# A change to a kernel

A Trainium2 kernel in raw Bass. Each change is traced through the code before it is run; then its result is given, and at the end why.

## The inputs

From the reference program:

~~~python
kernel_name = 'mk_adj_resnorm_d4_adj_r2_d7a6da'
~~~

The reference program's inputs, by name, type and shape:

~~~text
x: float32 [128, 64, 256]
adj: float32 [128, 64, 64]
nodemask: bool [128, 64]
L0_gnn_W_qkv: float32 [256, 1536]
L0_gnn_W_out: float32 [512, 256]
L0_gnn_b_out: float32 [256]
L1_gnn_W: float32 [256, 512]
L2_gnn_W1: float32 [512, 256]
L2_gnn_b1: float32 [512]
L2_gnn_gamma: float32 [512]
L2_gnn_beta: float32 [512]
L2_gnn_W2: float32 [256, 512]
L2_gnn_b2: float32 [256]
L3_gnn_Wqk: float32 [256, 256]
L3_gnn_bqk: float32 [256]
L3_gnn_Wl: float32 [256, 256]
L3_gnn_bl: float32 [256]
L3_gnn_Wr: float32 [256, 256]
L3_gnn_Wd: float32 [256, 1]
L3_gnn_bd: float32 [256]
~~~

## The kernel

This version passes the check below. Parts that the changes do not touch are left out, as marked.

~~~python
from contextlib import ExitStack
import concourse.bass as bass
from concourse import mybir
ALU = mybir.AluOpType
ACT = mybir.ActivationFunctionType
AX = mybir.AxisListType
F32 = mybir.dt.float32
F32R = mybir.dt.float32r
BF16 = mybir.dt.bfloat16
U8 = mybir.dt.uint8
P = 128
N = 64
D = 256
B = 128
H = 8
DH = 64
HID = 512
T = 4
GRP = B * N // (T * P)
TOK = T * P
C = D // P
HP = H // 2
HC = HID // P
NBIAS = 2 * D
EPS_LN = 1e-5
MIX = 0.33
BIG = 2.0 ** 120
PE_ORDER = [
# ... lines 29 to 39 left out
ACT_ORDER = [
# ... lines 41 to 51 left out
DVE_ORDER = [
# ... lines 53 to 63 left out
POOL_ORDER = [
# ... lines 65 to 69 left out
ORDERS = {"pe": PE_ORDER, "act": ACT_ORDER, "dve": DVE_ORDER, "pool": POOL_ORDER}
SCHEDULE = PE_ORDER
FILLS = {"graph_a": ["ht"], "graph_b": ["cnt"], "graph_c": ["sym"], "graph_m": ["meanT"], "graph_d": ["gT"],
# ... lines 73 to 76 left out
OFFSET = {"N": 0, "A": 1, "B": 2, "D": 3}
SEQ = [[] for _ in range(8)]
PLACE = {}
# ... lines 80 to 86 left out
READ_OUT = {
# ... lines 88 to 93 left out
PER = {
# ... lines 95 to 112 left out
def graph_layers(nc, x, x_t, adj, adj_row0, mask_rows, wqkv, w_out, b_out, w_mean_t, w1_t, b1_c, gamma_c, beta_c, w2_t, b2,
                 wqk_t, bqk_c, wl_t, bl, wr_t, wd_r, bd_r, ident_c, ones3_c, mrow_c, out):
    with ExitStack() as ctx:
        def sb(name, shape, dt=F32):
            return ctx.enter_context(nc.sbuf_tensor(name, shape, dt))
        def split(name, shape):
            return [sb(name + "_hi", shape, F32R), sb(name + "_lo", shape, F32R)]
        def part(pair, *at):
            return [p[at] for p in pair]
        wq = split("wq", [P, C, H * DH])
# ... lines 123 to 125 left out
        wm = split("wm", [P, 2 * C, D])
        w1 = split("w1", [P, C, HID])
        w2 = split("w2", [P, HC, D + 2])
        wqk = split("wqk", [P, C, D])
# ... lines 130 to 146 left out
        row0p = sb("row0p", [P, T * GRP, 3], BF16)
# ... lines 148 to 174 left out
        hT0 = sb("hT0", [P, T, P])
# ... lines 176 to 183 left out
        dn = sb("dn", [P, T])
        gmat = hT0
        gT = meanT
        def low_half(ap):
            return ap.rearrange("p t n -> p (t n)")[:, 0:T * P // 2].bitcast(BF16).rearrange("p (t n) -> p t n", t=T)
# ... lines 189 to 212 left out
        def lent(ap, n, m):
            return ap.rearrange("p (c n) -> p c n", n=m)[:, 0:n, :]
        def flat(ap):
            return ap.rearrange("p t n -> p (t n)")
        raw_q, raw_k, raw_v = r[:, 0:2, :], r[:, 2:4, :], lent(flat(xl[1][:, :, :]), C, HID)
        raw_o, raw_m, raw_1 = xl[2][:, :, :], yw[:, :, :], lent(flat(xl[0][:, :, :]), C, HID)
        raw_2, raw_lr = lent(flat(raw_q), HC, D), lent(flat(raw_k), HC, D)
        raw_qk = lent(flat(hT0[:, :, :]), C, D)
        b2row = flat(bhT[0:1, :, :])
        onesq = meanT[:, 1, :]
        onesf, row0 = meanT[:, 2, :], meanT[:, 3, 0:T * GRP]
        rem = [flat(xl[1][0:1, 0:2, :]), flat(xl[1][0:1, 2:4, :])]
        bank = [ctx.enter_context(nc.psum_tensor(f"bank{i}", [P, 512], F32)) for i in range(8)]
        SEM = {n: ctx.enter_context(nc.semaphore(n)) for n in PER}
        full = [ctx.enter_context(nc.semaphore(f"bank{i}_full")) for i in range(8)]
        weights_in = ctx.enter_context(nc.semaphore("weights_in"))
        qkv_in = [ctx.enter_context(nc.semaphore(f"{n}_weights_in")) for n in "qkv"]
        wo_in = ctx.enter_context(nc.semaphore("wo_in"))
        bias_in = ctx.enter_context(nc.semaphore("bias_in"))
        t_full = ctx.enter_context(nc.semaphore("t_full"))
        w2_scaled = ctx.enter_context(nc.semaphore("w2_scaled"))
        ones_ready = ctx.enter_context(nc.semaphore("ones_ready"))
        weights_ready = ctx.enter_context(nc.semaphore("weights_ready"))
        early_in = ctx.enter_context(nc.semaphore("early_in"))
        zero_ready = ctx.enter_context(nc.semaphore("zero_ready"))
        parted = ctx.enter_context(nc.semaphore("parted"))
        setup_dve = ctx.enter_context(nc.semaphore("setup_dve"))
        def count(sem, g, k, back=0):
            n = g * PER[sem] + (k - back * PER[sem])
            return (zero_ready, 6) if isinstance(n, int) and n <= 0 else (SEM[sem], n)
        def apart(eng, g):
            if not isinstance(g, int):
                eng.sem_inc(parted, 1)
        def unit(k):
            return prob[:, k - k % 2:k - k % 2 + 2, :, k % 2, :]
        def rows_of(ap):
            return ap.rearrange("p t h n -> p (t h) n")
        def bank_of(fill, i):
            return bank[PLACE[(fill, i)][0]]
        def filled(fill, i, g, back=0):
            b, at = PLACE[(fill, i)]
            own = SEQ[b][at][2]
            ahead = [own - off + (at >= k) for k, (_, _, off) in enumerate(SEQ[b])]
            if not isinstance(g, int):
                return full[b], g * len(ahead) + (sum(ahead) - back * len(ahead))
            if g < back:
                return zero_ready, 6
            return full[b], sum(min(max(g - back + x, 0), GRP) for x in ahead)
        def emptied(fill, i, g):
            b, at = PLACE[(fill, i)]
            own, back = SEQ[b][at][2], 0
            while True:
                at, back = (at - 1, back) if at else (len(SEQ[b]) - 1, back + 1)
                f, j, off = SEQ[b][at]
                if not isinstance(g, int) or 0 <= g + own - off - back < GRP:
                    break
                if g + own - back < 0:
                    return zero_ready, 6
            back += off - own
            if f in ("s_even", "s_odd"):
                return count("shift_ready", g, 2 * j + 1 + (f == "s_odd"), back)
            return count(READ_OUT[f], g, j + 1, back)
        def now_full(ins, fill, i):
            ins.then_inc(full[PLACE[(fill, i)][0]], 1)
        def rounds(eng, body):
            body(0, None, None, None)
            body(1, 0, None, None)
            body(2, 1, 0, None)
            body(3, 2, 1, 0)
            with eng.Fori(2, GRP - 2) as g:
                body(g + 2, g + 1, g, g - 1)
            body(None, GRP - 1, GRP - 2, GRP - 3)
            body(None, None, GRP - 1, GRP - 2)
            body(None, None, None, GRP - 1)
        def run(order, steps, n, a, b, d):
            group = {"N": n, "A": a, "B": b, "D": d}
            for stream, name, i in order:
                if group[stream] is not None and name in steps:
                    steps[name](group[stream], i)
        x_g = x.rearrange("(g t h) n d -> g (h n) t d", t=T, h=2)
# ... lines 293 to 299 left out
        def _(sp):
# ... lines 301 to 303 left out
            def load(n, a, b):
# ... lines 305 to 316 left out
                if b is not None:
                    sp.wait_ge(*count("meanT_ready", b, 1, 1))
                    if isinstance(b, int) and b == 0:
                        sp.wait_ge(zero_ready, 2)
                    for h in range(2):
                        sp.dma_start(adjB[h * N:(h + 1) * N, :, h * N:(h + 1) * N],
                                     adj_h[b, h]).then_inc(SEM["adjB_in"], 16)
            def last(d):
                sp.wait_ge(*count("sT_ready", d, 1, 1))
                for h in range(2):
                    sp.dma_start(adjC[h * N:(h + 1) * N, :, h * N:(h + 1) * N], adj_h[d, h]).then_inc(SEM["adjC_in"], 16)
            def store(d):
                for i in range(2):
                    sp.wait_ge(*count("x4_ready", d, i + 1))
                    sp.dma_start(out_g[d][:, 2 * i:2 * i + 2, :], xl[3][:, 2 * i:2 * i + 2, :]).then_inc(SEM["out_done"], 16)
            load(0, None, None)
            def matrix(dst, src):
                sp.dma_start(dst, src.rearrange("(c k) n -> k c n", k=P)).then_inc(weights_in, 16)
            for i, w in enumerate((raw_q, raw_k, raw_v)):
                sp.dma_start(w, wqkv[i].rearrange("(c k) n -> k c n", k=P)).then_inc(qkv_in[i], 16)
            sp.dma_start(raw_o, w_out.rearrange("(c k) n -> k c n", k=P)).then_inc(wo_in, 16)
            load(1, 0, None)
            matrix(raw_1, w1_t)
            sp.wait_ge(weights_ready, 1)
            matrix(raw_2, w2_t)
            matrix(raw_m, w_mean_t)
            matrix(raw_qk, wqk_t)
            sp.wait_ge(weights_ready, 2)
            matrix(raw_lr[:, 0:C, :], wl_t)
            matrix(raw_lr[:, C:2 * C, :], wr_t)
            sp.dma_start(bqk[:, :], bqk_c).then_inc(weights_in, 16)
            sp.dma_start(row0, adj_row0).then_inc(weights_in, 16)
            load(2, 1, 0)
            last(0)
# ... lines 351 to 363 left out
            store(GRP - 1)
            sp.wait_ge(*count("out_done", GRP - 1, 32))
        @block.gpsimd
        def _(pool):
            pool.memset(adjB[:, :, :], 0.0).then_inc(zero_ready, 1)
            pool.memset(adjC[:, :, :], 0.0).then_inc(zero_ready, 1)
            pool.memset(onesq[:, :], 1.0).then_inc(ones_ready, 1)
            pool.memset(negh[:, :], -0.5).then_inc(zero_ready, 1)
            pool.memset(bias3[:, :], 0.0).then_inc(zero_ready, 1)
            pool.memset(onescol[:, :], 1.0).then_inc(zero_ready, 1)
            pool.memset(one[:, :], 1.0).then_inc(zero_ready, 1)
            pool.wait_ge(zero_ready, 6)
            def residual(g, i):
                if isinstance(g, int) and g == 0:
                    pool.wait_ge(bias_in, 16 * 8)
                pool.wait_ge(*count("x_in", g, 16))
                pool.tensor_tensor(xin[:, :, :], xin[:, :, :],
                                   bout[:, :].rearrange("p (a d) -> p a d", a=1).broadcast_to([P, T, D]),
                                   ALU.add).then_inc(SEM["xb_ready"], 1)
            def inv_root(g, layer, name, lo, hi, k):
                pool.wait_ge(*count(f"mv{name}", g, hi))
                n = str(layer)
                apart(pool, g)
                pool.tensor_scalar(var[layer][:, lo:hi], mv[layer][:, lo:hi, 1], EPS_LN, None,
                                   ALU.add).then_inc(SEM[f"var{n}"], 1)
                pool.wait_ge(*count(f"var{n}", g, k + 1))
                pool.tensor_tensor(rstd[layer][:, lo:hi], var[layer][:, lo:hi], negh[:, lo:hi],
                                   ALU.pow).then_inc(SEM[f"rstd{n}"], 1)
            def graph_a(g, i):
                pool.wait_ge(*count("rdeg_ready", g, 1))
                pool.wait_ge(*count("adjB_in", g, 32))
                pool.wait_ge(*filled("meanT", 0, g, 1))
                pool.tensor_tensor(meanA[:, :, :], adjB[:, :, :],
                                   rdeg[:, :].rearrange("p (t a) -> p t a", a=1).broadcast_to([P, T, P]),
                                   ALU.mult).then_inc(SEM["meanA_ready"], 1)
            def graph_b(g, i):
                pool.wait_ge(*count("be_ready", g, 1))
                pool.wait_ge(*count("ht_ready", g, 1))
                pool.tensor_tensor(bhT[:, :, :], hT0[:, :, :],
                                   be[:, :].rearrange("p (t a) -> p t a", a=1).broadcast_to([P, T, P]),
                                   ALU.mult).then_inc(SEM["bht_ready"], 1)
            def sqsum(g, i):
                pool.wait_ge(*count("sq_ready", g, i + 1))
                if i > 1:
                    pool.wait_ge(*count("sqsum", g, i - 1))
                pool.tensor_tensor(r[:, 0, :], r[:, 0, :], r[:, i, :], ALU.add).then_inc(SEM["sqsum"], 1)
            def mean_h(g, i):
# ... lines 411 to 413 left out
                pool.tensor_tensor(var[4][:, i:i + 1], msq[:, i:i + 1], mean2[:, i:i + 1],
                                   ALU.subtract).then_inc(SEM["diff_h"], 1)
                pool.wait_ge(*count("diff_h", g, i + 1))
                apart(pool, g)
# ... lines 418 to 422 left out
            def gate_argument(g, i):
                pool.wait_ge(*count("sqsum", g, HC - 1))
                pool.tensor_tensor(gate[:, :, :], wd[:, :].rearrange("p (a d) -> p a d", a=1).broadcast_to([P, T, D]),
                                   deg[:, :].rearrange("p (t a) -> p t a", a=1).broadcast_to([P, T, D]),
                                   ALU.mult).then_inc(SEM["z_ready"], 1)
                pool.wait_ge(*count("z_ready", g, 1))
                pool.tensor_tensor(gate[:, :, :], gate[:, :, :],
                                   bd[:, :].rearrange("p (a d) -> p a d", a=1).broadcast_to([P, T, D]),
                                   ALU.add).then_inc(SEM["z_ready"], 1)
            def split_low(g, i):
                for c in range(C):
                    pool.wait_ge(*count("xT_hi", g, c + 1))
                    pool.tensor_tensor(xT[1][:, c, :], xTin[:, c, :], xT[0][:, c, :].bitcast(F32),
                                       ALU.subtract).then_inc(SEM["xT_lo"], 1)
            def soft(g, k):
                u = unit(k)
                pool.wait_ge(*count("rsum_ready", g, k + 1))
                pool.tensor_tensor(rows_of(u), rows_of(u), srec[:, k, :].rearrange("p (h a) -> p h a", a=1)
                                   .broadcast_to([P, 2 * HP, N]), ALU.mult).then_inc(SEM["prob_ready"], 1)
                pool.wait_ge(*count("prob_ready", g, k + 1))
                pool.wait_ge(*count("mix_ready", g, 1))
                t = k - k % 2
                pool.tensor_tensor(u, u, mix[:, t:t + 2, :].rearrange("p t (a n) -> p t a n", a=1)
                                   .broadcast_to([P, 2, HP, N]), ALU.add).then_inc(SEM["attn_ready"], 1)
            steps = {
                "soft": soft, "mask": residual,
                "norm0": lambda g, i: inv_root(g, 0, "0", 2 * i, 2 * i + 2, i),
                "graph_a": graph_a, "graph_b": graph_b, "gate": gate_argument, "split_low": split_low,
                "mean": lambda g, i: inv_root(g, 1, "1", 2 * i, 2 * i + 2, i),
                "hyper": lambda g, i: inv_root(g, 2, "2", 2 * i, 2 * i + 2, i),
                "out3": lambda g, i: inv_root(g, 3, "3", 2 * i, 2 * i + 2, i),
                "sqsum": sqsum, "mean_h": mean_h,
            }
            rounds(pool, lambda n, a, b, d: run(POOL_ORDER, steps, n, a, b, d))
        @block.scalar
        def _(act):
            def row(ap, n=P):
                return ap.rearrange("(a n) -> a n", a=1).broadcast_to([n, ap.shape[0]])
            act.dma_start(gam[:, :], gamma_c).then_inc(bias_in, 16)
            act.dma_start(bet[:, :], beta_c).then_inc(bias_in, 16)
            act.dma_start(b1c[:, :], b1_c).then_inc(bias_in, 16)
            act.dma_start(b2row[:, 0:D], row(b2, 1)).then_inc(bias_in, 16)
            act.dma_start(b2row[:, D:2 * D], row(bl, 1)).then_inc(bias_in, 16)
            act.dma_start(bout[:, :], row(b_out)).then_inc(bias_in, 16)
            act.dma_start(wd[:, :], row(wd_r)).then_inc(bias_in, 16)
            act.dma_start(bd[:, :], row(bd_r)).then_inc(bias_in, 16)
            act.wait_ge(zero_ready, 6)
            act.activation(warm[:, :], negh[:, :], ACT.Exp)
            def split(g, i):
                for c in range(C):
                    act.wait_ge(*count("xT_in", g, 32))
                    act.wait_ge(*filled("v", T - 1, g, 1))
                    act.activation(xT[0][:, c, :], xTin[:, c, :], ACT.Copy).then_inc(SEM["xT_hi"], 1)
            def copy_out(g, fill, i, dst, ready, func=ACT.Copy, **kw):
                act.wait_ge(*filled(fill, i, g))
                src = bank_of(fill, i)
                act.activation(dst, src[:, :], func, **kw).then_inc(SEM[ready], 1)
            def mixmat(g, i):
                act.wait_ge(*count("adjA_in", g, 16))
                act.activation(expA[:, :, :], adjA[:, :, :], ACT.Exp, scale=-1.0).then_inc(SEM["expA_ready"], 1)
            def val(g, i):
                act.wait_ge(*filled("v", i, g))
                src = bank_of("v", i)[:, :].rearrange("n (p e d) -> n e p d", e=2, d=DH)
                for gr in range(2):
                    for e in range(2):
                        ins = act.activation(v[e * N:(e + 1) * N, i, gr, :, :], src[gr * N:(gr + 1) * N, e], ACT.Copy)
                ins.then_inc(SEM["v_ready"], 1)
            def shift(g, k):
                act.wait_ge(*count("shift_ready", g, k + 1))
                act.activation(rows_of(unit(k)), rows_of(unit(k)), ACT.Exp,
                               scale=float(DH) ** -0.5).then_inc(SEM["exp_ready"], 1)
            def pv(g, i):
                act.wait_ge(*filled("oT", i, g))
                src = bank_of("oT", i)
                ins = act.activation(oT[0][:, i % 2:HP:2, :], src[:, :].rearrange("p (a n) -> p a n", a=HP // 2), ACT.Copy)
                ins.then_inc(SEM["oT_hi"], 1)
            def graph_a(g, i):
                act.wait_ge(*filled("ht", 0, g))
                src = bank_of("ht", 0)
                act.activation(flat(hTb[:, :, :]), src[:, 0:T * P // 2].bitcast(BF16), ACT.Copy)
                ins = act.activation(flat(hT0[:, :, :]), src[:, 0:T * P // 2].bitcast(BF16), ACT.Copy)
                ins.then_inc(SEM["ht_ready"], 1)
            def up(g, i):
                if isinstance(g, int) and g == 0 and i == 0:
                    act.wait_ge(bias_in, 16 * 8)
                copy_out(g, "up", i, r[:, i, :], "relu_ready", ACT.Relu, bias=b1c[:, i:i + 1])
            def hid_hi(g, i):
                act.wait_ge(*count("relu_ready", g, i + 1))
                act.activation(hT[0][:, i, :], r[:, i, :], ACT.Copy).then_inc(SEM["hT_hi"], 1)
            def sq(g, i):
                act.wait_ge(*count("hT_lo", g, i + 1))
                act.activation(r[:, i, :], r[:, i, :], ACT.Square).then_inc(SEM["sq_ready"], 1)
            def mean_h(g, i):
                act.wait_ge(*filled("down", i, g))
                act.activation(mean2[:, i:i + 1], bank_of("down", i)[:, D:D + 1], ACT.Square,
                               scale=1.0 / HID).then_inc(SEM["mean2_ready"], 1)
            def hyper(g, i):
                act.wait_ge(*count("z_ready", g, 2))
                act.activation(gate[:, 2 * i:2 * i + 2, :], gate[:, 2 * i:2 * i + 2, :], ACT.Tanh,
                               scale=0.5).then_inc(SEM["gate_ready"], 1)
            def qk(g, i):
                copy_out(g, "qk", i, qkT[:, i, :], "qk_tanh", ACT.Tanh, scale=0.25, bias=bqk[:, i:i + 1])
            steps = {
# ... lines 526 to 532 left out
                "graph_m": lambda g, i: copy_out(g, "meanT", 0, flat(meanT[:, :, :]), "meanT_ready"),
                "graph_d": lambda g, i: copy_out(g, "gT", 0, flat(gT[:, :, :]), "gT_ready"),
                "spread": lambda g, i: copy_out(g, "spread", i, spT[0][:, i, :], "spread_hi"),
                "hid_hi": hid_hi, "sq": sq, "mean_h": mean_h,
# ... lines 537 to 542 left out
        def _(dve):
            done = [0]
            def setup(ins):
                done[0] += 1
                ins.then_inc(setup_dve, 1)
                dve.wait_ge(setup_dve, done[0])
# ... lines 549 to 551 left out
            done[0] = 2
            def split_weight(pair, src):
                setup(dve.tensor_copy(pair[0][:, :, :], src))
                dve.tensor_tensor(pair[1][:, :, :], src, pair[0][:, :, :].bitcast(F32),
                                  ALU.subtract).then_inc(weights_ready, 1)
            for k, (pair, src) in enumerate(((wq, raw_q), (wk, raw_k), (wv, raw_v))):
                dve.wait_ge(qkv_in[k], 16)
                split_weight(pair, src)
            dve.wait_ge(wo_in, 16)
            setup(dve.tensor_scalar(raw_o, raw_o, MIX, None, ALU.mult))
            split_weight(wo, raw_o)
            def wide(ap, n):
                return ap.rearrange("p (t a) -> p t a", a=1).broadcast_to([ap.shape[0], ap.shape[1], n])
            def low_part(g, fill, i, lo, hi, name):
                dve.wait_ge(*count(f"{name}_hi", g, i + 1))
                src = bank_of(fill, i)[:, :]
                if len(lo.shape) == 3:
                    src = src.rearrange("p (a n) -> p a n", a=lo.shape[1])
                dve.tensor_tensor(lo, src, hi.bitcast(F32), ALU.subtract).then_inc(SEM[f"{name}_lo"], 1)
            def low_chunk(pair, fill, name):
                return lambda g, i: low_part(g, fill, i, pair[1][:, i, :], pair[0][:, i, :], name)
            def three_parts(dst, src, first, second):
                setup(dve.tensor_copy(dst[0], src))
                setup(dve.tensor_tensor(first, src, dst[0], ALU.subtract))
                setup(dve.tensor_copy(dst[1], first))
                setup(dve.tensor_copy(second, dst[1]))
                setup(dve.tensor_tensor(second, first, second, ALU.subtract))
                setup(dve.tensor_copy(dst[2], second))
            def bias_parts(src, lo, n):
                three_parts([bias3[row:row + 1, lo:lo + n] for row in (0, 32, 64)], src, rem[0][:, 0:n], rem[1][:, 0:n])
            def other_weights(i):
                if i == 0:
                    dve.wait_ge(weights_in, 16 * 8)
                    split_weight(w1, raw_1)
                    dve.wait_ge(bias_in, 16 * 8)
                    for c in range(HC):
                        dve.tensor_scalar(xl[2][:, c, :], raw_2[:, c, :], bet[:, c:c + 1], None,
                                          ALU.mult).then_inc(setup_dve, 1)
                    done[0] += HC
                    dve.wait_ge(setup_dve, done[0])
                    for c in range(HC):
                        dve.tensor_scalar(raw_2[:, c, :], raw_2[:, c, :], gam[:, c:c + 1], None,
                                          ALU.mult).then_inc(w2_scaled, 1)
                    dve.wait_ge(zero_ready, 6)
                    bias_parts(b2row, 0, 2 * D)
                if i == 1:
                    split_weight(wm, raw_m)
                    split_weight(wqk, raw_qk)
                if i == 2:
                    three_parts([row0p[:, :, k] for k in range(3)], row0, gmat[:, 0, 0:T * GRP],
                                gT[:, 0, 0:T * GRP])
                    dve.wait_ge(t_full, 1)
                    dve.tensor_copy(tbc[:, :], bank[7][:, 0:D]).then_inc(setup_dve, 1)
                    done[0] += 1
                    setup(dve.scalar_tensor_tensor(out=raw_2, in0=bank[7][:, D:2 * D].rearrange("p (a d) -> p a d", a=1)
                                                   .broadcast_to([P, HC, D]), scalar=-1.0 / HID, in1=raw_2,
                                                   op0=ALU.mult, op1=ALU.add))
                    ones = one[:, :].rearrange("p (a k) -> p a k", a=1).broadcast_to([P, HC, 2])
                    setup(dve.tensor_copy(w2[0][:, :, D:D + 2], ones))
                    setup(dve.tensor_tensor(w2[1][:, :, D:D + 2], ones, ones, ALU.subtract))
                    split_weight([half[:, :, 0:D] for half in w2], raw_2)
                if i == 3:
                    setup(dve.tensor_scalar(raw_lr, raw_lr, 0.5, None, ALU.mult))
                    setup(dve.tensor_scalar(bqk[:, :], bqk[:, :], 0.5, None, ALU.mult))
                    split_weight(wlr, raw_lr)
            def pv(g, i):
                low_part(g, "oT", i, oT[1][:, i % 2:HP:2, :], oT[0][:, i % 2:HP:2, :], "oT")
                if isinstance(g, int) and g == 0 and i < 2:
                    other_weights(i)
            def norm(g, layer, src, lo, hi):
                n = str(layer)
                for t in range(lo, hi):
                    dve.bn_stats(stats[layer][:, t, :], src[:, t, :]).then_inc(SEM[f"stats{n}"], 1)
                for t in range(lo, hi):
                    dve.wait_ge(*count(f"stats{n}", g, t + 1))
                    apart(dve, g)
                    dve.bn_aggr(mv[layer][:, t, :], stats[layer][:, t, :]).then_inc(SEM[f"mv{n}"], 1)
            def scale(g, layer, x, lo, hi, ready, k):
                n = str(layer)
                dve.wait_ge(*count(f"rstd{n}", g, k + 1))
                for t in range(lo, hi):
                    ins = dve.tensor_scalar(x[:, t, :], x[:, t, :], mv[layer][:, t, 0:1],
                                            rstd[layer][:, t:t + 1], ALU.subtract, ALU.mult)
                ins.then_inc(SEM[ready], 1)
            def mask(g, i):
                dve.wait_ge(*count("mask_in", g, 16))
                dve.scalar_tensor_tensor(out=mi[:, :, :], in0=masks[:, 0:T * P].rearrange("p (t n) -> p t n", n=P),
                                         scalar=mcst[:, 0:1], in1=mcst[:, 1:1 + P].rearrange("p (a n) -> p a n", a=1)
                                         .broadcast_to([4, T, P]), op0=ALU.max, op1=ALU.mult)\
                   .then_inc(SEM["mask_rows"], 1)
                dve.tensor_scalar(flat(mj[:, :, :]), masks[:, T * P:T * (P + N)], mcst[:, 0:1], None,
                                  ALU.max).then_inc(SEM["mask_rows"], 1)
            def mixmat(g, i):
                dve.wait_ge(*filled("mixmat", 0, g))
                src = bank_of("mixmat", 0)
                dve.wait_ge(*count("expA_ready", g, 1))
                dve.wait_ge(*count("adjA_in", g, 16))
                dve.tensor_tensor(mix[:, :, :], expA[:, :, :], adjA[:, :, :], ALU.add).then_inc(SEM["mix_sum"], 1)
                dve.wait_ge(*count("mix_sum", g, 1))
                ins = dve.scalar_tensor_tensor(out=flat(mix[:, :, :]), in0=src[:, 0:T * N], scalar=-0.5 * BIG,
                                               in1=flat(mix[:, :, :]), op0=ALU.is_ge, op1=ALU.mult)
                ins.then_inc(SEM["mix_ready"], 1)
            def shift(g, k):
                fill = "s_odd" if k % 2 else "s_even"
                dve.wait_ge(*filled(fill, k // 2, g))
                src = bank_of(fill, k // 2)[:, :].rearrange("p (h n) -> p h n", n=N)
                dve.tensor_reduce(smax[:, k, :], src, AX.X, ALU.max).then_inc(SEM["max_ready"], 1)
                dve.wait_ge(*count("max_ready", g, k + 1))
                dve.tensor_tensor(rows_of(unit(k)), src, wide(smax[:, k, :], N),
                                  ALU.subtract).then_inc(SEM["shift_ready"], 1)
            def soft(g, k):
                dve.wait_ge(*count("exp_ready", g, k + 1))
                dve.tensor_reduce(ssum[:, k, :], rows_of(unit(k)), AX.X, ALU.add).then_inc(SEM["sum_ready"], 1)
                dve.wait_ge(*count("sum_ready", g, k + 1))
                dve.reciprocal(srec[:, k, :], ssum[:, k, :]).then_inc(SEM["rsum_ready"], 1)
            def norm0(g, i):
                lo, hi = 2 * i, 2 * i + 2
                dve.wait_ge(*filled("out0", i, g))
                src = bank_of("out0", i)
                dve.wait_ge(*count("xb_ready", g, 1))
                ins = dve.tensor_tensor(flat(xl[0][:, lo:hi, :]), src[:, :], flat(xin[:, lo:hi, :]), ALU.add)
                ins.then_inc(SEM["sum0_ready"], 1)
                dve.wait_ge(*count("sum0_ready", g, i + 1))
                norm(g, 0, xl[0], lo, hi)
                if isinstance(g, int) and g == 0 and i == 0:
                    other_weights(2)
            def scale0(g, i):
                scale(g, 0, xl[0], 2 * i, 2 * i + 2, "x1_ready", i)
                if isinstance(g, int) and g == 0 and i == 1:
                    other_weights(3)
            def graph_a(g, i):
                dve.wait_ge(*count("adjB_in", g, 32))
                dve.tensor_scalar(edge[:, :, :], adjB[:, :, :], 0.0, None, ALU.not_equal).then_inc(SEM["edge_ready"], 1)
                dve.tensor_reduce(deg[:, :], adjB[:, :, :], AX.X, ALU.add).then_inc(SEM["deg_ready"], 1)
                dve.wait_ge(*count("deg_ready", g, 1))
                dve.tensor_scalar(degm[:, :], deg[:, :], 1e-6, None, ALU.max).then_inc(SEM["degmax"], 1)
                dve.wait_ge(*count("degmax", g, 1))
                dve.reciprocal(rdeg[:, :], degm[:, :]).then_inc(SEM["rdeg_ready"], 1)
# ... lines 690 to 708 left out
            def graph_c(g, i):
                dve.wait_ge(*filled("sym", 0, g))
                src = bank_of("sym", 0)
                dve.wait_ge(*count("dn_ready", g, 1))
                ins = dve.tensor_tensor(gmat[:, :, :], src[:, :].rearrange("p (t n) -> p t n", t=T),
                                        wide(dn[:, :], P), ALU.mult)
                ins.then_inc(SEM["g_ready"], 1)
            def mean(g, i):
                lo, hi = 2 * i, 2 * i + 2
                dve.wait_ge(*filled("mean", i, g))
                src = bank_of("mean", i)
                dve.wait_ge(*count("x1_ready", g, 2))
                ins = dve.scalar_tensor_tensor(out=flat(xl[1][:, lo:hi, :]), in0=src[:, :], scalar=0.0,
                                               in1=flat(xl[0][:, lo:hi, :]), op0=ALU.max, op1=ALU.add)
                ins.then_inc(SEM["sum1_ready"], 1)
                dve.wait_ge(*count("sum1_ready", g, i + 1))
                norm(g, 1, xl[1], lo, hi)
            def hid_lo(g, i):
                dve.wait_ge(*count("hT_hi", g, i + 1))
                dve.tensor_tensor(hT[1][:, i, :], r[:, i, :], hT[0][:, i, :].bitcast(F32),
                                  ALU.subtract).then_inc(SEM["hT_lo"], 1)
            def stat(g, i):
                dve.wait_ge(*filled("stat", 0, g))
                dve.tensor_scalar(msq[:, :], bank_of("stat", 0)[:, 0:T], 1.0 / HID, EPS_LN, ALU.mult,
                                  ALU.add).then_inc(SEM["msq_ready"], 1)
            def evict(g, i):
                dve.wait_ge(*count("rstd_h", g, i + 1))
                ins = dve.scalar_tensor_tensor(out=yw[:, i, :], in0=bank_of("down", i)[:, 0:D], scalar=rstd[4][:, i:i + 1],
                                               in1=tbc[:, :], op0=ALU.mult, op1=ALU.add)
                ins.then_inc(SEM["down_ready"], 1)
            def qk(g, i):
                dve.wait_ge(*count("qk_tanh", g, i + 1))
                dve.tensor_scalar(qkT[:, i, :], qkT[:, i, :], 1.0, None, ALU.add).then_inc(SEM["qk_ready"], 1)
            def hyper(g, i):
                lo, hi = 2 * i, 2 * i + 2
                dve.wait_ge(*filled("hyper", i, g))
                src = bank_of("hyper", i)
                dve.wait_ge(*count("x2_ready", g, 2))
                dve.wait_ge(*count("out_done", g, 32, 1))
                ins = dve.scalar_tensor_tensor(out=flat(xl[2][:, lo:hi, :]), in0=flat(xl[1][:, lo:hi, :]), scalar=2.0,
                                               in1=src[:, :], op0=ALU.mult, op1=ALU.add)
                ins.then_inc(SEM["sum2_ready"], 1)
                dve.wait_ge(*count("sum2_ready", g, i + 1))
                norm(g, 2, xl[2], lo, hi)
            def gated(g, k):
                scale(g, 2, xl[2], 2 * k, 2 * k + 2, "x3_ready", k)
                dve.wait_ge(*count("x3_ready", g, k + 1))
                dve.wait_ge(*count("gate_ready", g, k + 1))
                dve.scalar_tensor_tensor(out=flat(xg[:, 2 * k:2 * k + 2, :]),
                                         in0=flat(gate[:, 2 * k:2 * k + 2, :]), scalar=1.0,
                                         in1=flat(xl[2][:, 2 * k:2 * k + 2, :]),
                                         op0=ALU.add, op1=ALU.mult).then_inc(SEM["xg_ready"], 1)
# ... lines 761 to 774 left out
            def out3(g, i):
                lo, hi = 2 * i, 2 * i + 2
                dve.wait_ge(*filled("out3", i, g))
                src = bank_of("out3", i)
                ins = dve.scalar_tensor_tensor(out=flat(xl[3][:, lo:hi, :]), in0=src[:, :], scalar=0.0,
                                               in1=flat(xl[2][:, lo:hi, :]), op0=ALU.max, op1=ALU.add)
                ins.then_inc(SEM["sum3_ready"], 1)
                dve.wait_ge(*count("sum3_ready", g, i + 1))
                norm(g, 3, xl[3], lo, hi)
# ... lines 784 to 797 left out
        def _(pe):
            pe.wait_ge(setup_dve, 2)
            def product(out_ap, pairs, ready=(), fresh=True, last=True):
                for j, (l, rr) in enumerate(pairs):
                    if j >= len(pairs) - len(ready):
                        pe.wait_ge(*ready[j - len(pairs) + len(ready)])
                    pe.matmul(out_ap, l[0], rr[0], start=(fresh and j == 0), stop=False, skip_group_check=not fresh)
                    pe.matmul(out_ap, l[0], rr[1], start=False, stop=False, skip_group_check=not fresh)
                    ins = pe.matmul(out_ap, l[1], rr[0], start=False, stop=(last and j == len(pairs) - 1), skip_group_check=not fresh)
                return ins
            def tile_of(pair, c, t):
                return [x[:, c, t * P:(t + 1) * P] for x in pair]
            def chunk(pair, c, cols=slice(None)):
                return [x[:, c, cols] for x in pair]
            def mixmat(g, i):
                pe.wait_ge(*count("mask_rows", g, 2))
                pe.wait_ge(*emptied("mixmat", 0, g))
                dst = bank_of("mixmat", 0)
                apart(pe, g)
                for t in range(T):
                    ins = pe.matmul(dst[:, t * N:(t + 1) * N], mi[:, t, :], mj[:, t, :],
                                    start=True, stop=True)
                now_full(ins, "mixmat", 0)
            def w2_sums():
                pe.wait_ge(ones_ready, 1)
                pe.wait_ge(w2_scaled, HC)
                for k, mat in enumerate((xl[2], raw_2)):
                    for c in range(HC):
                        ins = pe.matmul(bank[7][:, k * D:(k + 1) * D], onesq[:, :], mat[:, c, :], start=(c == 0),
                                        stop=(c == HC - 1))
                ins.then_inc(t_full, 1)
            def proj(name, w, g, i):
                if isinstance(g, int) and g == 0 and i == 0:
                    pe.wait_ge(weights_ready, 1 if name == "q" else 2)
                pe.wait_ge(*count("xT_lo", g, 2))
                pe.wait_ge(*emptied(name, i, g))
                dst = bank_of(name, i)
                now_full(product(dst[:, :], [(chunk(w, c, slice(i * P, (i + 1) * P)), chunk(xT, c)) for c in range(C)]), name, i)
            def val(g, i):
                if isinstance(g, int) and g == 0 and i == 0:
                    pe.wait_ge(weights_ready, 3)
                pe.wait_ge(*emptied("v", i, g))
                dst = bank_of("v", i)
                now_full(product(dst[:, :], [(tile_of(xT, c, i), chunk(wv, c)) for c in range(C)]), "v", i)
# ... lines 842 to 867 left out
            def turnp(g, i):
                pe.wait_ge(*count("attn_ready", g, i - i % 2 + 2))
                pe.wait_ge(*emptied("pT", i, g))
                dst = bank_of("pT", i)
                for p in range(HP):
                    ins = pe.transpose(dst[:, p * P:(p + 1) * P],
                                       prob[:, i, p].rearrange("p e n -> p (e n)"), ident[:, :])
                now_full(ins, "pT", i)
            def pv(g, i):
                if i % 2:
                    return
                pe.wait_ge(*count("pT_ready", g, i + 2))
                pe.wait_ge(*count("v_ready", g, i + 2))
                for odd in range(2):
                    pe.wait_ge(*emptied("oT", i + odd, g))
                    apart(pe, g)
                ins = [None, None]
                for k in range(2):
                    for pair in range(HP // 2):
                        for gr in range(2):
                            for odd in range(2):
                                p = 2 * pair + odd
                                col = (pair * 2 + k) * P + gr * N
                                for e in range(2):
                                    rows, to = slice(e * N, (e + 1) * N), (e + odd) % 2
                                    ins[odd] = pe.matmul(bank_of("oT", i + odd)[to * N:(to + 1) * N, col:col + N],
                                                         v[rows, i + k, gr, p, :], pT[rows, k, p, gr * N:(gr + 1) * N],
                                                         start=True, stop=True, skip_group_check=True)
                for odd in range(2):
                    now_full(ins[odd], "oT", i + odd)
            def both(dst, lo):
                pe.matmul(dst[:, :], ones3[0:96, :], bias3[:, lo:lo + D].rearrange("p (a d) -> p a d", a=1)
                          .broadcast_to([96, 2, D]), start=True, stop=False, skip_group_check=True)
            def two_tiles(name, i, pairs_of, bias=None, ready=()):
                dst = bank_of(name, i)
                if bias is not None:
                    both(dst, bias)
                for k in range(2):
                    ins = product(dst[:, k * D:(k + 1) * D], pairs_of(2 * i + k), ready if k == 0 else (), bias is None,
                                  bias is None or k == 1)
                now_full(ins, name, i)
            def out0(g, i):
                if isinstance(g, int) and g == 0 and i == 0:
                    w2_sums()
                    pe.wait_ge(weights_ready, 4)
                pe.wait_ge(*count("oT_lo", g, 2 * i + 2))
                pe.wait_ge(*emptied("out0", i, g))
                two_tiles("out0", i, lambda t: [(tile_of(oT, p, t % 2), chunk(wo, p)) for p in range(HP)])
            def turned(name, g, i, src, ready, n):
                pe.wait_ge(*emptied(name, i, g))
                dst = bank_of(name, i)
                for t in range(T):
                    if i == 0 and t % (T // n) == 0:
                        pe.wait_ge(*count(ready, g, t * n // T + 1))
                    ins = pe.transpose(dst[:, t * P:(t + 1) * P], src[:, t, i * P:(i + 1) * P], ident[:, :])
                now_full(ins, name, i)
            def graph_a(g, i):
                pe.wait_ge(*count("edge_ready", g, 1))
                pe.wait_ge(*emptied("ht", 0, g))
                dst = bank_of("ht", 0)[:, 0:T * P // 2].bitcast(BF16)
                for t in range(T):
                    ins = pe.transpose(dst[:, t * P:(t + 1) * P], edge[:, t, :], identb[:, :])
                now_full(ins, "ht", 0)
            def graph_b(g, i):
                pe.wait_ge(*count("ht_ready", g, 1))
                pe.wait_ge(*emptied("cnt", 0, g))
                dst = bank_of("cnt", 0)
                for t in range(T):
                    pe.matmul(dst[:, t:t + 1], edge[:, t, :], onescol[:, 0:1], start=True, stop=True)
                for t in range(T):
                    ins = pe.matmul(dst[:, T + 3 * t:T + 3 * t + 3], hTb[:, t, :],
                                    row0p[:, bass.ds(g * T + t, 1), :].rearrange("p a k -> p (a k)"),
                                    start=True, stop=True)
                now_full(ins, "cnt", 0)
            def graph_c(g, i):
                pe.wait_ge(*count("bht_ready", g, 1))
                pe.wait_ge(*emptied("sym", 0, g))
                dst = bank_of("sym", 0)
                for t in range(T):
                    ins = pe.matmul(dst[:, t * P:(t + 1) * P], hT0[:, t, :], bhT[:, t, :], start=True, stop=True)
                now_full(ins, "sym", 0)
            def graph_m(g, i):
                pe.wait_ge(*count("meanA_ready", g, 1))
                pe.wait_ge(*emptied("meanT", 0, g))
                dst = bank_of("meanT", 0)
                for t in range(T):
                    ins = pe.transpose(dst[:, t * P:(t + 1) * P], meanA[:, t, :], ident[:, :])
                now_full(ins, "meanT", 0)
            def graph_d(g, i):
                pe.wait_ge(*count("g_ready", g, 1))
                pe.wait_ge(*emptied("gT", 0, g))
                dst = bank_of("gT", 0)
                for t in range(T):
                    ins = pe.transpose(dst[:, t * P:(t + 1) * P], gmat[:, t, :], ident[:, :])
                now_full(ins, "gT", 0)
            def gathered(name, g, i, src, mat, halves=None):
                pe.wait_ge(*emptied(name, i, g))
                dst = bank_of(name, i)
                for t in range(T):
                    if halves and i == 0 and t % 2 == 0:
                        pe.wait_ge(*count(halves, g, t // 2 + 1))
                    ins = pe.matmul(dst[:, t * P:(t + 1) * P], src[:, t, i * P:(i + 1) * P], mat[:, t, :],
                                    start=True, stop=True)
                now_full(ins, name, i)
            def agg(g, i):
                pe.wait_ge(*count("meanT_ready", g, 1))
                gathered("agg", g, i, xl[0], meanT)
            def mean(g, i):
                if isinstance(g, int) and g == 0 and i == 0:
                    pe.wait_ge(weights_ready, 6)
                pe.wait_ge(*count("turn1_lo", g, 2))
                pe.wait_ge(*emptied("mean", i, g))
                two_tiles("mean", i, lambda t: [(tile_of(x1T, c, t), chunk(wm, c)) for c in range(C)]
                          + [(tile_of(aggT, c, t), chunk(wm, C + c)) for c in range(C)],
                          ready=[count("agg_lo", g, c + 1) for c in range(C)])
            def spread(g, i):
                pe.wait_ge(*count("gT_ready", g, 1))
                gathered("spread", g, i, xl[1], gT, "x2_ready")
            def up(g, i):
                if isinstance(g, int) and g == 0 and i == 0:
                    pe.wait_ge(weights_ready, 9)
                pe.wait_ge(*emptied("up", i, g))
                dst = bank_of("up", i)
                now_full(product(dst[:, :], [(chunk(w1, c, slice(i * P, (i + 1) * P)), chunk(spT, c)) for c in range(C)],
                                 [count("spread_lo", g, c + 1) for c in range(C)]), "up", i)
            def down(g, i):
                pe.wait_ge(*emptied("down", i, g))
                now_full(product(bank_of("down", i)[:, 0:D + 2], [(tile_of(hT, c, i), chunk(w2, c)) for c in range(HC)],
                                 [count("hT_lo", g, c + 1) for c in range(HC)]), "down", i)
            def stat(g, i):
                pe.wait_ge(*count("sqsum", g, HC - 1))
                pe.wait_ge(*emptied("stat", 0, g))
                apart(pe, g)
                for t in range(T):
                    ins = pe.matmul(bank_of("stat", 0)[:, t:t + 1], r[:, 0, t * P:(t + 1) * P], one[:, 0:1],
                                    start=True, stop=True)
                now_full(ins, "stat", 0)
            def hyper(g, i):
                pe.wait_ge(*count("down_ready", g, 2 * i + 2))
                pe.wait_ge(*emptied("hyper", i, g))
                dst = bank_of("hyper", i)
                both(dst, 0)
                for k in range(2):
                    ins = pe.matmul(dst[:, k * D:(k + 1) * D], gT[:, 2 * i + k, :], yw[:, 2 * i + k, :], start=False,
                                    stop=(k == 1), skip_group_check=True)
                now_full(ins, "hyper", i)
            def qk(g, i):
                pe.wait_ge(*emptied("qk", i, g))
                dst = bank_of("qk", i)
                now_full(product(dst[:, :], [(chunk(wqk, c, slice(i * P, (i + 1) * P)), chunk(xgT, c)) for c in range(C)],
                                 ready=[count("turn3_lo", g, c + 1) for c in range(C)]), "qk", i)
            def simi(g, i):
                pe.wait_ge(*count("qk_ready", g, 2))
                pe.wait_ge(*emptied("sim", 0, g))
                dst = bank_of("sim", 0)
                for t in range(T):
                    for c in range(C):
                        tile = qkT[:, c, t * P:(t + 1) * P]
                        ins = pe.matmul(dst[:, t * P:(t + 1) * P], tile, tile, start=(c == 0), stop=(c == C - 1))
                now_full(ins, "sim", 0)
            def turn_s(g, i):
                pe.wait_ge(*count("s_ready", g, 1))
                pe.wait_ge(*emptied("turn_s", 0, g))
                dst = bank_of("turn_s", 0)
                for t in range(T):
                    ins = pe.transpose(dst[:, t * P:(t + 1) * P], smat[:, t, :], ident[:, :])
                now_full(ins, "turn_s", 0)
            def agg3_(g, i):
                pe.wait_ge(*count("sT_ready", g, 1))
                gathered("agg3", g, i, xg, sT)
            def out3(g, i):
                pe.wait_ge(*emptied("out3", i, g))
                two_tiles("out3", i, lambda t: [(tile_of(xgT, c, t), chunk(wlr, C + c)) for c in range(C)]
                          + [(tile_of(agg3, c, t), chunk(wlr, c)) for c in range(C)], D,
                          [count("agg3_lo", g, c + 1) for c in range(C)])
# ... lines 1043 to 1053 left out
def kernel(**inputs):
# ... lines 1055 to 1082 left out
    for name, arr in arrays.items():
        arr = _np.ascontiguousarray(arr)
        maps[f"in_{name}"] = arr
        args.append(nc.dram_tensor(f"in_{name}", arr.shape, _mybir.dt.from_np(arr.dtype), kind="ExternalInput").ap())
    out = nc.dram_tensor("out_x", (B, N, D), F32, kind="ExternalOutput").ap()
# ... lines 1088 to 1091 left out
~~~

## The check

Each version is built for the chip and then run in the instruction-level simulator with its race detector on. The run must end, and the outputs must be finite and agree with the reference within bounds. A version can fail by a data race, a semaphore race, a deadlock, NaN or inf, wrong values, a read of memory that it has not written, or a refusal by the build. The simulator fills memory that was never written with NaN and refuses most reads of bytes that still belong to an earlier tile. The race detector takes semaphore waits and drains, with what follows from them, as order. Queue order serves between TensorE's matmuls and transposes, except in the row-tile case below; on another engine it does not order a compute instruction's write after an earlier compute instruction's read, whatever the distance. It also counts as data races, when nothing orders them, two engines on one PSUM bank and 32-partition quadrant, reads included; two matmuls from different row tiles of one tiling mode into one bank and quadrant; and two Pool instructions in which different Q7 cores both read or both write the same 16 partitions, the cores being counted from each operand's start partition. A wait on an engine's compute instruction covers its earlier compute instructions. Most reads of SBUF or PSUM bytes last written under another tensor's name are refused, padding included.

## Change 1, to the kernel above

~~~diff
--- before.py
+++ after.py
@@ -233,6 +233,8 @@
         w2_scaled = ctx.enter_context(nc.semaphore("w2_scaled"))
         ones_ready = ctx.enter_context(nc.semaphore("ones_ready"))
         weights_ready = ctx.enter_context(nc.semaphore("weights_ready"))
+        rounded = ctx.enter_context(nc.semaphore("weights_rounded"))
+        others_ready = ctx.enter_context(nc.semaphore("other_weights_ready"))
         early_in = ctx.enter_context(nc.semaphore("early_in"))
         zero_ready = ctx.enter_context(nc.semaphore("zero_ready"))
         parted = ctx.enter_context(nc.semaphore("parted"))
@@ -444,6 +446,11 @@
                 t = k - k % 2
                 pool.tensor_tensor(u, u, mix[:, t:t + 2, :].rearrange("p t (a n) -> p t a n", a=1)
                                    .broadcast_to([P, 2, HP, N]), ALU.add).then_inc(SEM["attn_ready"], 1)
+                if isinstance(g, int) and g == 0 and k == T - 1:
+                    for n, (pair, src) in enumerate(((w1, raw_1), (wm, raw_m), (wqk, raw_qk))):
+                        pool.wait_ge(rounded, n + 1)
+                        pool.tensor_tensor(pair[1][:, :, :], src, pair[0][:, :, :].bitcast(F32),
+                                           ALU.subtract).then_inc(others_ready, 1)
             steps = {
                 "soft": soft, "mask": residual,
                 "norm0": lambda g, i: inv_root(g, 0, "0", 2 * i, 2 * i + 2, i),
@@ -496,8 +503,14 @@
                 src = bank_of("oT", i)
                 ins = act.activation(oT[0][:, i % 2:HP:2, :], src[:, :].rearrange("p (a n) -> p a n", a=HP // 2), ACT.Copy)
                 ins.then_inc(SEM["oT_hi"], 1)
+                if isinstance(g, int) and g == 0 and i == 0:
+                    act.wait_ge(weights_in, 16 * 8)
+                    for pair, src in ((w1, raw_1), (wm, raw_m), (wqk, raw_qk)):
+                        act.activation(pair[0][:, :, :], src, ACT.Copy).then_inc(rounded, 1)
             def graph_a(g, i):
                 act.wait_ge(*filled("ht", 0, g))
+                if isinstance(g, int) and g == 0:
+                    act.wait_ge(others_ready, 3)
                 src = bank_of("ht", 0)
                 act.activation(flat(hTb[:, :, :]), src[:, 0:T * P // 2].bitcast(BF16), ACT.Copy)
                 ins = act.activation(flat(hT0[:, :, :]), src[:, 0:T * P // 2].bitcast(BF16), ACT.Copy)
@@ -582,7 +595,6 @@
             def other_weights(i):
                 if i == 0:
                     dve.wait_ge(weights_in, 16 * 8)
-                    split_weight(w1, raw_1)
                     dve.wait_ge(bias_in, 16 * 8)
                     for c in range(HC):
                         dve.tensor_scalar(xl[2][:, c, :], raw_2[:, c, :], bet[:, c:c + 1], None,
@@ -592,11 +604,6 @@
                     for c in range(HC):
                         dve.tensor_scalar(raw_2[:, c, :], raw_2[:, c, :], gam[:, c:c + 1], None,
                                           ALU.mult).then_inc(w2_scaled, 1)
-                    dve.wait_ge(zero_ready, 6)
-                    bias_parts(b2row, 0, 2 * D)
-                if i == 1:
-                    split_weight(wm, raw_m)
-                    split_weight(wqk, raw_qk)
                 if i == 2:
                     three_parts([row0p[:, :, k] for k in range(3)], row0, gmat[:, 0, 0:T * GRP],
                                 gT[:, 0, 0:T * GRP])
@@ -614,10 +621,12 @@
                     setup(dve.tensor_scalar(raw_lr, raw_lr, 0.5, None, ALU.mult))
                     setup(dve.tensor_scalar(bqk[:, :], bqk[:, :], 0.5, None, ALU.mult))
                     split_weight(wlr, raw_lr)
+                    dve.wait_ge(zero_ready, 6)
+                    bias_parts(b2row, 0, 2 * D)
             def pv(g, i):
                 low_part(g, "oT", i, oT[1][:, i % 2:HP:2, :], oT[0][:, i % 2:HP:2, :], "oT")
-                if isinstance(g, int) and g == 0 and i < 2:
-                    other_weights(i)
+                if isinstance(g, int) and g == 0 and i == 0:
+                    other_weights(0)
             def norm(g, layer, src, lo, hi):
                 n = str(layer)
                 for t in range(lo, hi):
@@ -669,6 +678,8 @@
                 dve.wait_ge(*filled("out0", i, g))
                 src = bank_of("out0", i)
                 dve.wait_ge(*count("xb_ready", g, 1))
+                if isinstance(g, int) and g == 0 and i == 0:
+                    dve.wait_ge(others_ready, 1)
                 ins = dve.tensor_tensor(flat(xl[0][:, lo:hi, :]), src[:, :], flat(xin[:, lo:hi, :]), ALU.add)
                 ins.then_inc(SEM["sum0_ready"], 1)
                 dve.wait_ge(*count("sum0_ready", g, i + 1))
@@ -974,7 +985,7 @@
                 gathered("agg", g, i, xl[0], meanT)
             def mean(g, i):
                 if isinstance(g, int) and g == 0 and i == 0:
-                    pe.wait_ge(weights_ready, 6)
+                    pe.wait_ge(others_ready, 2)
                 pe.wait_ge(*count("turn1_lo", g, 2))
                 pe.wait_ge(*emptied("mean", i, g))
                 two_tiles("mean", i, lambda t: [(tile_of(x1T, c, t), chunk(wm, c)) for c in range(C)]
@@ -985,7 +996,8 @@
                 gathered("spread", g, i, xl[1], gT, "x2_ready")
             def up(g, i):
                 if isinstance(g, int) and g == 0 and i == 0:
-                    pe.wait_ge(weights_ready, 9)
+                    pe.wait_ge(others_ready, 3)
+                    pe.wait_ge(weights_ready, 6)
                 pe.wait_ge(*emptied("up", i, g))
                 dst = bank_of("up", i)
                 now_full(product(dst[:, :], [(chunk(w1, c, slice(i * P, (i + 1) * P)), chunk(spT, c)) for c in range(C)],
~~~

### Trace

1. Diff inventory.
- Two semaphores are created: `rounded` and `others_ready`.
- Pool `soft`, at g == 0 and k == T-1 = 3: three subtracts into w1, wm and wqk low halves, reading raw_1, raw_m, raw_qk and the high halves. Each waits `rounded` and increments `others_ready`.
- Act `pv`, at g == 0 and i == 0: waits `weights_in` 128, then three Copies into the high halves, each incrementing `rounded`.
- Act `graph_a`, g == 0: waits `others_ready` 3.
- DVE `other_weights(0)`: loses the w1 split and `bias_parts` with its `zero_ready` wait. Block `i == 1` goes away.
- DVE `other_weights(3)`: gains `zero_ready` 6 and `bias_parts`. DVE `pv` calls only `other_weights(0)`.
- DVE `norm0`, g == 0 and i == 0: waits `others_ready` 1.
- PE `mean` waits `others_ready` 2. PE `up` waits `others_ready` 3 and `weights_ready` 6.

2. Semaphore totals. `weights_ready` was q 1, k 2, v 3, o 4, w1 5, wm 6, wqk 7, w2 8, wlr 9. After the change it is q 1, k 2, v 3, o 4, w2 5, wlr 6. `up` at 6 therefore means wlr is done. `out0` at 4 still means wo. SP's `weights_ready` 1 and 2 are unaffected. `others_ready` goes 1 for w1, 2 for wm, 3 for wqk, and `rounded` likewise; each has a single incrementing engine. Counts agree.

3. `weights_in`: raw_1, raw_2, raw_m, raw_qk, wl, wr, bqk, row0 make eight DMAs of 16, so 128 means all have landed. Act's wait at `act.wait_ge(weights_in, 16 * 8)` covers all three sources. That is the only value waited on, so partial DMA increments cannot satisfy it early.

4. Operands. The Pool subtract takes SBUF operands only, with the same F32R output and bitcast form as `split_low`, so no PSUM is touched. The Act Copy writes F32R in SBUF, as `split` does into xT[0]. Shapes: w1 [P,2,512] against raw_1 [P,2,512]; wm [P,4,256] against yw; wqk [P,2,256] against raw_qk, which is `lent(flat(hT0), C, D)`, the 512 columns of hT0. All match.

5. Can Pool and Act wait on each other? Pool reaches the new block after attn_ready 4 of group 0. Act's `pv(0,0)` needs oT 0, which PE fills after `pT_ready` 2; `turnp` for units 0 and 1 needs `attn_ready` 2. Those increments precede the Pool block in its own program. Act then only needs the weight DMAs, which depend on `weights_ready` 2. The orders themselves are left out, but the printed waits show no cycle.

6. Who overwrites raw_1 = xl[0]? DVE `norm0(0,0)` writes xl[0][:, 0:2, :]. The added `dve.wait_ge(others_ready, 1)` follows Pool's w1 subtract, and that subtract waited `rounded` 1, so Act's read is also behind it. Closed by that wait.

7. raw_m = yw. Its first new writer is DVE `evict`, which needs rstd_h and the `down` fill. That lies after `up`, and PE `up` waits `others_ready` 3. Closed there.

8. raw_qk = hT0, and the names that share hT0. `gmat = hT0`, and `onesq`, `onesf`, `row0` sit in meanT instead. Act `graph_a(0)` writes hT0 and now waits `others_ready` 3, which closes that writer. Is there an earlier one? `other_weights(2)` begins with `three_parts([row0p...], row0, gmat[:, 0, 0:T * GRP], gT[:, 0, 0:T * GRP])`. GRP = 128*64/512 = 16, so T*GRP = 64 and `first` is hT0[:, 0, 0:64], that is raw_qk[:, 0, 0:64]. `three_parts` writes it: `setup(dve.tensor_tensor(first, src, dst[0], ALU.subtract))`. Before the change, `split_weight(wqk, raw_qk)` ran on DVE at `pv(0,1)`; its low-half read came earlier on DVE with later setup waits in between. Now the reader is Pool.

9. What orders that DVE write after Pool's third subtract? `other_weights(2)` is called at the end of DVE `norm0(0,0)`. The waits there are: `filled("out0", 0, 0)`, `xb_ready` 1, `others_ready` 1, then `sum0_ready`, `stats0`, and inside `three_parts` only `setup_dve`. `others_ready` 1 is the w1 subtract; wm and wqk are the second and third Pool instructions after it. The `out0` fill for i = 0 needs `oT_lo` 2, hence units 0 and 1 only, and `weights_ready` 4; neither reaches past the Pool block. `xb_ready` 1 comes from Pool `residual(0)`, which waits only for its x load and bias. POOL_ORDER is left out, so its place relative to soft 3 is unseen; only a `residual` issued after the block would cover the subtracts, and in that case the added `others_ready` 1 wait would have no purpose.

10. Is Act's read of raw_qk safe from that same write? Act's three Copies follow `oT_hi` 1 and precede Act's `pv(0,1)`. DVE `pv(0,1)` waits `oT_hi` 2, which covers Act's earlier instructions, and PE out0 needs `oT_lo` 2. So Act's read is ordered, and the Pool read alone stays open.

11. In time: after w1's increment Pool still has wm (1024 columns) and wqk (512 columns), and the Trainium skill puts a two-input Pool operation at about 2.6 cycles per element, so over 3 µs. DVE meanwhile has one add of 512 columns, two bn_stats, two bn_aggr and one small copy before its write. The two can overlap, and the wqk low half could take wrong values in columns 0 to 63 of chunk 0. The race detector needs no overlap, only the lack of order.

12. Remaining moves. `bias_parts` now runs in `other_weights(3)`, after wlr's last split. Its scratch `rem` is in xl[1], whose raw_v was consumed at wv; DVE `mean` writes it later in DVE program order, past setup waits. PE reads bias3 in `hyper` behind `down_ready`, a later DVE instruction, so the values are written. b2row lies in bhT, which Pool `graph_b(0)` overwrites after `be_ready`; the DVE `graph_b` and the order list are left out, so that pair stays undecided.

13. The dropped `zero_ready` 6 wait before `other_weights(2)` reads `one`: DVE has waited `others_ready` 1, and Pool reached it only after its own `pool.wait_ge(zero_ready, 6)`. Closed by that chain.

14. Weighing: the DVE write of hT0[:, 0, 0:64] against Pool's read of raw_qk for wqk has no ordering wait among the printed lines, since `others_ready` 1 stops two instructions short. The bhT question is only possible. No deadlock, build refusal or unwritten read appears. The forecast is a data race on hT0, found in the opening group; wrong values would be a consequence of the same fault.

Verdict before the run: it fails with a data race (chance of passing: 9 in 100).

### Result

The version failed with a data race.

~~~text
RaceCondition: Single-core race (core 0)
WRITE(hT0) without proper synchronization with prior op READ(hT0) which is Pool instruction #28, but this WRITE is only synchronized with Pool instructions through #26.
Prior Instruction I-278 :  PL TensorTensor wait:S[weights_rounded]>=3 out=[dt.float32r@wqk_lo_set:[[512, 128], [1, 512]]] in=[dt.float32@hT0_set:[[512, 128], [1, 512]], dt.float32@wqk_hi_set:[[512, 128], [1, 512]]] op=AluOpType.subtract  update:S[other_weights_ready]++1
Current Instruction I-1791 : DVE TensorTensor wait:S[setup_dve]>=12 out=[dt.float32@hT0_set:[[512, 128], [1, 64]]] in=[dt.float32@meanT_set+384:[[512, 128], [1, 64]], dt.bfloat16@row0p_set:[[192, 128], [3, 64]]] op=AluOpType.subtract  update:S[setup_dve]++1
~~~

## Trying a fix

Step 9 found it: DVE I-1791 writes `first`, 64 columns of hT0, while I-278, Pool #28, reads them as raw_qk. The wait for `others_ready` 1 covers Pool only through #26; the write needs 3, supplied just before `three_parts`, leaving norm0's add at 1.

~~~diff
--- before.py
+++ after.py
@@ -606,4 +606,5 @@
                                           ALU.mult).then_inc(w2_scaled, 1)
                 if i == 2:
+                    dve.wait_ge(others_ready, 3)
                     three_parts([row0p[:, :, k] for k in range(3)], row0, gmat[:, 0, 0:T * GRP],
                                 gT[:, 0, 0:T * GRP])
~~~

`others_ready` 3 comes from the wqk subtract itself, so the hT0 write follows it. The same Pool block already has to be reached for count 1, and Act issues all three copies together, so no new cycle appears. The remaining risk is the moved `bias_parts`: its read of b2row in bhT must precede Pool `graph_b(0)`, which likely holds because `be_ready` likely comes from a later DVE step. This weighs little. Chance of passing: 88 in 100.

The patched version passed the check.

The run confirms that no race or wrong value is left in the simulator; the patched version was not run on a chip. The wait cures the fault and keeps Pool's three subtracts. It gives up overlap: DVE's `row0` and w2 preparation now waits for Pool's wm and wqk work. Raising `norm0`'s wait to 3 would also order the write, but would hold the add too. That the `b2row` read was likely safe rested on left-out DVE lines.

## Why change 1 failed

A semaphore wait orders a write behind the instructions that its count includes and behind what those are ordered after, but not behind an instruction that its engine issues later. In the passing kernel both accesses were on DVE, and DVE's later waits on its own instructions, the one on `three_parts`' first copy among them, covered the earlier subtract.

The Trainium skill's overview says that engines run in parallel and that unsynced access to the same memory is a real hazard, so a chip could compute part of wqk's low half from overwritten inputs; not run.

The trace in hindsight. Step 9 decided it, and steps 8 and 10 hold: the alias is real, and Act's read is ordered. Recounted: `weights_ready` totals of 5 for w2 and 6 for wlr, eight weight DMAs giving 128, and 1536 columns at 2.6 cycles, about 3.3 µs. One slip is found: step 9 calls wm and wqk the second and third Pool instructions after the w1 subtract, but they are the second and third of the three, so the first and second after it, as step 14's "two instructions short" has it.

Steps 5 and 9 leaned on the left-out order lists. The message settles step 9's doubt: `xb_ready` did not carry Pool's later subtracts. Step 12 left the `b2row` and `bhT` pair undecided; the patched version keeps the moved `bias_parts` call and passes, so the checker finds no fault there. Step 11's overlap in time remains not run.

To carry over. When one of several weight splits moves to another engine, list every alias of its source buffer, scratch uses included, and check that the next writer is ordered, by the count that it waits for or by a chain of waits, after that split and not merely after the first one.
